# A change to a kernel

A Trainium2 kernel in raw Bass. Each change is traced through the code before it is run; then its result is given, and at the end why.

## The inputs

From the reference program:

~~~python
kernel_name = 'mk_adj_preln_d2_adj_r2_13f6dd'
~~~

The reference program's inputs, by name, type and shape:

~~~text
x: float32 [2048, 512]
adj: float32 [2048, 2048]
L0_gnn_adj_scaling_factor: float32 []
L0_gnn_weight: float32 [512, 512]
L0_gnn_wgt_alpha: float32 []
L0_gnn_act_alpha: float32 []
L0_gnn_act_alpha2: float32 []
~~~

## The kernel

This version passes the check below. Parts that the changes do not touch are left out, as marked.

~~~python
import numpy as np
import concourse.bass as bass
from concourse import mybir
from contextlib import ExitStack
P = 128
N = 2048
D = 512
T = N // P
KD = D // P
W = N // 2
# ... lines 11 to 29 stand in the diff
    ds = bass.ds
    ctx = ExitStack()
    with ctx:
        def sb(name, cols, dt=f32):
            return ctx.enter_context(nc.sbuf_tensor(name, [P, cols], dt))
        def pb(name, cols, dt=f32):
            return ctx.enter_context(nc.psum_tensor(name, [P, cols], dt))
        def sem(name):
            return ctx.enter_context(nc.semaphore(name))
        at = sb("at", T * PAIR, f16)
        feat = sb("feat", T * D)
        featp = feat[:, :].bitcast(f16)
        small = sb("small", T * D, f16)
        a_in = sb("a_in", 4 * W)
        zp = a_in[:, :].bitcast(f16)
# ... lines 45 to 51 stand in the diff
        scal = sb("scal", 4)
# ... lines 53 to 59 stand in the diff
        pause = sb("pause", 1)
        var = sb("var", 2 * T)
        inv = sb("inv", 2 * T)
        nt1 = sb("nt1", 2 * T)
        nt2 = sb("nt2", 2 * T)
        rowsum = sb("rowsum", UNITS)
        mask = sb("mask", T)
        rd = sb("rd", T)
        shift = sb("shift", T)
        cz = sb("cz", T)
        wstat = sb("wstat", 4)
        colp = sb("colp", UNITS * B)
        late_shift = sb("late_shift", T)
        cols = sb("cols", T)
        def late(tile, off, cols, dt):
            v = at[:, tile * PAIR + off:tile * PAIR + off + cols * (2 if dt == f32 else 1)]
            return v.bitcast(f32) if dt == f32 else v
        w_raw = late(14, 0, KD * D, f32)
        w_int = late(13, 0, KD * D, f16)
        hq = [late(13, 2048 + 1024 * k, 2 * D, f16) for k in range(2)]
        xq = [late(12, 2048 * k, 2 * D, f32) for k in range(2)]
        sq = [late(11, 2048 * k, 2 * D, f32) for k in range(2)]
        hT = [late(10, 1024 * k, 2 * D, f16) for k in range(2)]
        ps_a = pb("ps_a", 2 * D)
        ps_b = pb("ps_b", 2 * D)
        ps_p = pb("ps_p", 2 * D)
        ps_h = pb("ps_h", D)
        ps_m = pb("ps_m", D)
# ... lines 88 to 99 stand in the diff
            return ps_p[:, (r % 2) * D:(r % 2 + 1) * D]
        scal_in = sem("scal_in")
# ... lines 102 to 114 stand in the diff
        wst_ps = sem("wst_ps")
        w_scaled = sem("w_scaled")
        w_ready = sem("w_ready")
# ... lines 118 to 131 stand in the diff
        athi = sem("athi")
        atlo = sem("atlo")
        prod_done = sem("prod_done")
# ... lines 135 to 137 left out
        late_ready = sem("late_ready")
# ... lines 139 to 141 left out
        slo = sem("slo")
# ... lines 143 to 149 left out
        x_tiles = x.rearrange("(t p) d -> p t d", p=P)
        out_tiles = out.rearrange("(t p) d -> p t d", p=P)
# ... lines 152 to 169 stand in the diff
            return split[:, (2 * k + lo) * W:(2 * k + lo + 1) * W]
        def at_half(r, lo, h):
            return at[:, r * PAIR + lo * N + h * W:r * PAIR + lo * N + (h + 1) * W]
        def at_block(r, lo, j):
            return at[:, ds(r * PAIR + lo * N + j * P, P)]
        def at_across(h, lo, j):
            return at4[:, B * h:B * (h + 1), lo, j * P:(j + 1) * P]
        def g_part(t, lo):
            return featp[:, ds(t * 2 * D + lo * D, D)]
        def z_part(j, lo):
            if j < B:
# ... lines 181 to 195 stand in the diff
                  .then_inc(arr_sem(u), 16)
            def rows_again(u):
                sp.wait_ge(turned, before(u) + 1)
                sp.wait_ge(rs_done, before(u) + 1)
                rows(u)
            def store_x1(t):
                sp.wait_ge(x1_ready, t + 1)
# ... lines 203 to 227 stand in the diff
            for k in range(4):
                for t in range(4 * k, 4 * k + 4):
                    sp.wait_ge(x1_stored[t], 16)
                sp.dma_start(feat3[:, 4 * k:4 * k + 4, :], out_tiles[:, 4 * k:4 * k + 4, :]).then_inc(x1_back[k], 16)
            for t in range(T):
                sp.wait_ge(y_out, t + 1)
                sp.dma_start(out_tiles[:, t:t + 1, :], feat3[:, t:t + 1, :]).then_inc(out_stored, 16)
            sp.wait_ge(out_stored, 16 * T)
        @block.gpsimd
        def _(pool):
            nc.gpsimd.memset(mean_of[:, :], 1.0 / P).then_inc(consts, 1)
            nc.gpsimd.memset(ident32[:, :], 0.0).then_inc(consts, 1)
            pool.wait_ge(consts, 2)
            nc.gpsimd.affine_select(out=ident32[:, :], in_=ident32[:, :], compare_op=ALU.not_equal, fill=1.0,
# ... lines 242 to 274 stand in the diff
                  .then_inc(athi, 1)
            def normalise(n):
                if 2 * n in GROUPS:
                    act.wait_ge(shift_ready, GROUPS.index(2 * n) + 1)
                if n >= 2:
                    act.wait_ge(hq_ready, n - 1)
                for t in (2 * n, 2 * n + 1):
                    last = nc.scalar.activation(xq[n % 2][:, (t % 2) * D:(t % 2 + 1) * D], feat[:, t * D:(t + 1) * D],
                                                ACT.Relu, bias=shift[:, t:t + 1], scale=rd[:, t:t + 1])
                last.then_inc(xn_ready, 1)
# ... lines 285 to 350 stand in the diff
                act.wait_ge(x1_stored[t], 16)
                act.wait_ge(gt_ready, t + 1)
# ... lines 353 to 360 stand in the diff
                    act.wait_ge(half_used, used(v - 2))
                nc.scalar.activation(part(v % 2, 0), sum_in(v), ACT.Copy).then_inc(shi, 1)
# ... lines 363 to 389 stand in the diff
                z_hi(t)
        @block.vector
        def _(dve):
            count = [0]
            def link(ins, fill=None):
                ins.then_inc(chain, 1)
                count[0] += 1
# ... lines 397 to 412 stand in the diff
                if t % 2 == 0:
                    dve.wait_ge(x_in[t // 2], 16)
                return nc.vector.bn_stats(stats(t), feat[:, t * D:(t + 1) * D])
            def aggr(n, fill=None):
                for t in (2 * n, 2 * n + 1):
                    last = nc.vector.bn_aggr(mv[:, 2 * t:2 * t + 2], stats(t))
# ... lines 419 to 457 stand in the diff
                                               at_half(u // 2, 0, u % 2), ALU.mult, ALU.subtract).then_inc(atlo, 1)
            for k in range(KD):
                if k % 2 == 0:
                    dve.wait_ge(w_in[k // 2], 16)
                last = nc.vector.bn_stats(st[:, 6 * k:6 * k + 6], w_raw[:, k * D:(k + 1) * D])
            link(last)
            nc.vector.bn_aggr(wstat[:, 0:2], st[:, 0:6 * KD]).then_inc(wst_ready, 1)
            bn(0)
            dve.wait_ge(wst_ready, 1)
            dve.wait_ge(wst_ps, 1)
            link(nc.vector.tensor_tensor(wstat[:, 2:3], wstat[:, 0:1], ps_m[:, 0:1], ALU.subtract))
            nc.vector.scalar_tensor_tensor(wstat[:, 3:4], wstat[:, 2:3], wstat[:, 2:3], wstat[:, 1:2],
# ... lines 470 to 532 stand in the diff
                nc.vector.scalar_tensor_tensor(xr, l0_bank(r), c_out, xr, ALU.mult, ALU.add).then_inc(x1_ready, 1)
# ... lines 534 to 554 stand in the diff
                link(nc.vector.scalar_tensor_tensor(rd[:, a:b], inv[:, T + a:T + b], SG, inv[:, a:b],
# ... lines 556 to 579 stand in the diff
                                        ALU.subtract).then_inc(g_ready, 1)
            def sum_unit(v):
# ... lines 582 to 588 stand in the diff
                    link(last)
                    diag = u[:, (j % B) * P:(j % B + 1) * P]
                    last = nc.vector.scalar_tensor_tensor(diag, ident[:, :], 2 * SA, diag, ALU.mult, ALU.add)
                last.then_inc(sum_ready, 1)
            def sum_lo(v):
                dve.wait_ge(shi, v + 1)
                nc.vector.tensor_tensor(part(v % 2, 1), sum_in(v), part(v % 2, 0), ALU.subtract).then_inc(slo, 1)
            def z_lo(t):
# ... lines 597 to 630 stand in the diff
                    sum_unit(v + 1)
                sum_lo(v)
            for t in range(B, T):
                z_lo(t)
            for t in range(T):
# ... lines 636 to 638 left out
                nc.vector.scalar_tensor_tensor(xr, BANK[t % 2], 1.0 / (SA * SZ), xr, ALU.mult, ALU.add)\
                  .then_inc(y_out, 1)
        @block.tensor
        def _(pe):
            pe.wait_ge(consts, 4)
            for n, col in enumerate((0, 3)):
                pe.wait_ge(wst_ready, n + 1)
                nc.tensor.matmul(ps_m[:, n:n + 1], mean_of[:, :], wstat[:, col:col + 1], start=True, stop=True)\
# ... lines 647 to 673 stand in the diff
                last.then_inc(hT_ps, 1)
            def turn(u):
# ... lines 676 to 683 stand in the diff
                last.then_inc(turned, 1)
            def layer0(r, js):
                if js[0] == 0:
                    if 2 <= r < 14:
                        pe.wait_ge(x1_ready, r - 1)
                    pe.wait_ge(atlo, 2 * r + 2)
                for j in js:
                    if r == 0 and j % 2 == 0:
                        pe.wait_ge(sq_ready, j // 2 + 1)
                    for lo in range(2):
                        last = nc.tensor.matmul(l0_bank(r), at_block(r, lo, j), small[:, j * D:(j + 1) * D],
# ... lines 695 to 752 stand in the diff
                                pe.wait_ge(atlo, UNITS)
                            if t >= 4:
# ... lines 755 to 757 left out
                    for lo, g_lo in ((0, 0), (0, 1), (1, 0)):
                        last = nc.tensor.matmul(BANK[t], part(k, lo)[:, t * P:(t + 1) * P], g_part(j, g_lo),
                                                start=(first and lo + g_lo == 0), stop=False)
                last.then_inc(half_used, 1)
            def second_last(h, k, j, v):
                pe.wait_ge(slo, v + 1)
                if h == 0:
                    pe.wait_ge(g_ready, j + 1)
                for t in range(B):
# ... lines 767 to 769 left out
                    last.then_inc(z_ps, 1)
# ... lines 771 to 781 left out
            def third(c, n, first):
                t = 2 * c + n
                if first:
                    pe.wait_ge(z_ready, B + n + 1)
# ... lines 786 to 793 left out
                last.then_inc(y_done, 1)
# ... lines 795 to 816 left out
~~~

## The check

Each version is built for the chip and then run in the instruction-level simulator with its race detector on. The run must end, and the outputs must be finite and agree with the reference within bounds. A version can fail by a data race, a semaphore race, a deadlock, NaN or inf, wrong values, a read of memory that it has not written, or a refusal by the build. The simulator fills memory that was never written with NaN and refuses most reads of bytes that still belong to an earlier tile.

## Change 1, to the kernel above

~~~diff
--- before.py
+++ after.py
@@ -11,19 +11,18 @@
 B = W // P
 UNITS = 2 * T
 PAIR = 2 * N
-RING = 6
-EARLY = 6
-AHEAD = 14
+RING = 4
+AHEAD = 12
 ACT_LEVELS = 2 ** 4 - 1
 WGT_LEVELS = 2 ** 3 - 1
 SA = 256.0
 SG = 256.0
 SZ = 32.0
-GROUPS = (0, 2, 6, 10, T)
-LATE_GROUPS = (0, 13, 15, T)
+GROUPS = (0, 2, 4, 8, 12, T)
+LATE_GROUPS = (0, 13, T)
+LATE_SUMS = (2, 3)
 MAGIC = 1.5 * 2.0 ** 23
 EPS = 1e-5
-ACT_COPIES = 4
 def gnn_kernel(nc, x, adj, adj_scale, weight, wgt_alpha, act_alpha, act_alpha2, out):
     f32, f16 = mybir.dt.float32, mybir.dt.float16
     ALU, ACT, AXIS = mybir.AluOpType, mybir.ActivationFunctionType, mybir.AxisListType
@@ -45,7 +44,6 @@
         split = sb("split", 2 * 2 * W, f16)
         splitf = split[:, :].bitcast(f32)
         tmp = sb("tmp", 2 * D)
-        junk = tmp[:, 0:D].bitcast(f16)
         ident = sb("ident", P, f16)
         ident32 = sb("ident32", P)
         mean_of = sb("mean_of", P)
@@ -53,7 +51,7 @@
         rec = sb("rec", 4)
         cst = sb("cst", 8)
         c_act, c_sup, c_out, c_wgt = cst[:, 0:1], cst[:, 1:2], cst[:, 2:3], cst[:, 3:4]
-        pos_magic, b_wgt = cst[:, 4:5], cst[:, 5:6]
+        b_wgt = cst[:, 4:5]
         st = sb("st", 8 * 6)
         mv = sb("mv", T * 2)
         mv3 = mv[:, :].rearrange("p (t two) -> p t two", two=2)
@@ -88,12 +86,12 @@
         BANK = [ps_a[:, 0:D], ps_a[:, D:2 * D], ps_b[:, 0:D], ps_b[:, D:2 * D], ps_h[:, :], ps_m[:, :],
                 ps_p[:, 0:D], ps_p[:, D:2 * D]]
         def turn_bank(u):
-            return ps_a if u < EARLY or u % 2 == 0 else ps_b
+            return ps_p if u < 2 else ps_b if u % 2 == 0 else ps_a
         def turn_before(u):
-            return u if u <= EARLY else u - 1
+            return 0 if u in (0, 2) else u - 1 if u > 3 else 1 if u == 1 else 0
         hT_ps_bank = [ps_h[:, :].bitcast(f16), ps_m[:, :].bitcast(f16)]
-        def sup_bank(t):
-            return ps_b[:, (t % 2) * D:(t % 2 + 1) * D]
+        def sup_banks(m):
+            return ps_b if m % 2 == 0 else ps_a
         def l0_bank(r):
             if r >= 14:
                 return (ps_h, ps_m)[r - 14][:, :]
@@ -102,13 +100,13 @@
         w_in = [sem("w_in0"), sem("w_in1")]
         x_in = [sem(f"x_in{n}") for n in range(T // 2)]
         a_arr = [sem(f"a_arr{k}") for k in range(AHEAD)]
+        s_pre = [sem(f"s_pre{k}") for k in range(2)]
         s_arr = [sem(f"s_arr{k}") for k in range(4)]
         x1_stored = [sem(f"x1_stored{t}") for t in range(T)]
         x1_back = [sem(f"x1_back{k}") for k in range(4)]
         out_stored = sem("out_stored")
         consts = sem("consts")
         chain = sem("chain")
-        magic_set = sem("magic_set")
         var_ready = sem("var_ready")
         sd_ready = sem("sd_ready")
         wst_ready = sem("wst_ready")
@@ -118,14 +116,12 @@
         c_wgt_ready = sem("c_wgt_ready")
         shift_ready = sem("shift_ready")
         xn_ready = sem("xn_ready")
-        xq_ready = sem("xq_ready")
         hq_ready = sem("hq_ready")
         hT_ps = sem("hT_ps")
         hT_ready = sem("hT_ready")
-        hT_moved = sem("hT_moved")
         sup_ps = sem("sup_ps")
         sup_out = sem("sup_out")
-        sup_clamped = sem("sup_clamped")
+        sup_rounded = sem("sup_rounded")
         sq_ready = sem("sq_ready")
         turned = sem("turned")
         rs_done = sem("rs_done")
@@ -152,18 +148,22 @@
         feat3 = feat[:, :].rearrange("p (t d) -> p t d", d=D)
         at4 = at[:, :].rearrange("p (r two i) -> p r two i", two=2, i=N)
         def unit_in(u):
-            if EARLY <= u < AHEAD:
-                tile = (15, 9, 8, 7)[(u - EARLY) // 2]
-                return late(tile, u % 2 * 2 * W, W, f32)
-            k = u % RING if u < EARLY else (u - AHEAD) % RING
-            return a_in[:, k * W:(k + 1) * W] if k < 4 else splitf[:, (k - 4) * W:(k - 3) * W]
+            if RING <= u < AHEAD:
+                return late((9, 8, 7, 15)[(u - RING) // 2], u % 2 * 2 * W, W, f32)
+            return a_in[:, (u % RING) * W:(u % RING + 1) * W]
         def before(u):
             return u - AHEAD if u < AHEAD + RING else u - RING
-        SLOT = (2, 3, 0, 1)
-        LAST_USER = [max(u for u in range(AHEAD, UNITS) if (u - AHEAD) % RING == k) for k in SLOT]
         def sum_in(v):
-            k = SLOT[v % 4]
+            if v == 0:
+                return splitf[:, W:2 * W]
+            if v == 1:
+                return tmp[:, :]
+            k = (v - 2) % 4
             return a_in[:, k * W:(k + 1) * W]
+        def sum_arrival(v):
+            return s_pre[v] if v < 2 else s_arr[(v - 2) % 4]
+        def sum_arrivals(v):
+            return 16 if v < 2 else 16 * ((v - 2) // 4 + 1)
         def used(v):
             return v - v // T + 1
         def part(k, lo):
@@ -181,15 +181,14 @@
                 return small[:, (2 * j + lo) * D:(2 * j + lo + 1) * D]
             return zp[:, (2 * (j - B) + lo) * D:(2 * (j - B) + lo + 1) * D]
         def arr_sem(u):
-            return a_arr[u] if u < AHEAD else a_arr[(u - AHEAD) % RING]
+            return a_arr[u] if u < AHEAD else a_arr[u % RING]
+        TURNS = {r: [2 * r + 4, 2 * r + 5] for r in range(4, T - 2)}
+        TURNS.update({1: [4, 5, 6], 2: [7, 8], 3: [9, 10, 11]})
         def arrivals(u):
             return 16 if u < AHEAD else 16 * ((u - AHEAD) // RING + 2)
         @block.sync
         def _(sp):
-            for h in range(2):
-                sp.dma_start(w_raw[:, 2 * h * D:2 * (h + 1) * D].rearrange("p (k d) -> p k d", d=D),
-                             weight.rearrange("(k p) d -> p k d", p=P)[:, 2 * h:2 * h + 2, :]).then_inc(w_in[h], 16)
-            for n in range(T // 2):
+            def load_x(n):
                 sp.dma_start(feat3[:, 2 * n:2 * n + 2, :], x_tiles[:, 2 * n:2 * n + 2, :]).then_inc(x_in[n], 16)
             def rows(u):
                 sp.dma_start(unit_in(u), adj[(u // 2) * P:(u // 2 + 1) * P, (u % 2) * W:(u % 2 + 1) * W])\
@@ -203,25 +202,34 @@
                 sp.dma_start(out_tiles[:, t:t + 1, :], feat3[:, t:t + 1, :]).then_inc(x1_stored[t], 16)
             def sums(v):
                 h, j = v // T, v % T
-                sp.dma_start(sum_in(v), adj[j * P:(j + 1) * P, h * W:(h + 1) * W]).then_inc(s_arr[v % 4], 16)
-            def first_sums(v, last_user):
-                sp.wait_ge(turned, last_user + 1)
-                sp.wait_ge(rs_done, last_user + 1)
-                sums(v)
-            for u in range(AHEAD):
+                sp.dma_start(sum_in(v), adj[j * P:(j + 1) * P, h * W:(h + 1) * W]).then_inc(sum_arrival(v), 16)
+            for h in range(2):
+                sp.dma_start(w_raw[:, 2 * h * D:2 * (h + 1) * D].rearrange("p (k d) -> p k d", d=D),
+                             weight.rearrange("(k p) d -> p k d", p=P)[:, 2 * h:2 * h + 2, :]).then_inc(w_in[h], 16)
+            for n in range(4):
+                load_x(n)
+            rows(0)
+            rows(1)
+            for n in range(4, T // 2):
+                load_x(n)
+            for u in range(2, AHEAD):
                 rows(u)
+            sums(0)
+            sums(1)
             for u in range(AHEAD, UNITS):
                 rows_again(u)
-                if u % 2 and u >= 17:
-                    store_x1((u - 17) // 2)
-            for t in range(8, 12):
-                store_x1(t)
-            for v in range(4):
-                first_sums(v, LAST_USER[v])
+                if u % 2 and u >= 13:
+                    store_x1((u - 13) // 2)
+            store_x1(10)
+            for v in range(2, 6):
+                sp.wait_ge(turned, UNITS - 6 + v + 1)
+                sp.wait_ge(rs_done, UNITS - 6 + v + 1)
+                sums(v)
+            store_x1(11)
             store_x1(12)
-            for v in range(4, UNITS):
-                if v in (4, 5, 6):
-                    store_x1(v + 9)
+            for v in range(6, UNITS):
+                if v in (6, 7, 8):
+                    store_x1(v + 7)
                 sp.wait_ge(slo, v - 3)
                 sums(v)
             sp.wait_ge(z_ps, 2 * B)
@@ -242,33 +250,21 @@
                                     base=0, pattern=[[-1, P]], channel_multiplier=1).then_inc(consts, 1)
             pool.wait_ge(consts, 3)
             nc.gpsimd.tensor_copy(ident[:, :], ident32[:, :]).then_inc(consts, 1)
-            def rows_out(n):
-                pool.wait_ge(xq_ready, n + 1)
-                if n >= 2:
-                    pool.wait_ge(hT_ps, n - 1)
-                nc.gpsimd.tensor_scalar(hq[n % 2], xq[n % 2], -MAGIC, 1.0, ALU.add, ALU.mult).then_inc(hq_ready, 1)
-            def support_out(m):
-                pool.wait_ge(sup_clamped, m + 1)
-                nc.gpsimd.tensor_scalar(small[:, 2 * m * D:2 * (m + 1) * D], sq[m % 2], -MAGIC, 1.0,
-                                        ALU.add, ALU.mult).then_inc(sq_ready, 1)
-            for n in range(T // 2):
-                rows_out(n)
-                if n >= 3:
-                    support_out(n - 3)
-            for m in range(T // 2 - 3, T // 2):
-                support_out(m)
         @block.scalar
         def _(act):
-            for n, v in enumerate((adj_scale, wgt_alpha, act_alpha, act_alpha2)):
+            for n, v in ((2, act_alpha), (1, wgt_alpha), (3, act_alpha2), (0, adj_scale)):
                 act.dma_start(scal[:, n:n + 1], v.partition_broadcast(P)).then_inc(scal_in, 16)
             def root(n, a, b):
                 act.wait_ge(var_ready, n)
                 nc.scalar.activation(nt1[:, a:b], var[:, a:b], ACT.Sqrt).then_inc(sd_ready, 1)
+            def group_root(g):
+                root(g + 1, GROUPS[g] + (g > 0), GROUPS[g + 1] + 1)
+            def late_sqrt(g):
+                root(6 + g, 0 if g == 0 else T + LATE_GROUPS[g], T + LATE_GROUPS[g + 1])
             def row_sum(u):
                 act.wait_ge(arr_sem(u), arrivals(u))
-                if u:
-                    act.wait_ge(rs_done, u)
-                nc.scalar.activation(junk, unit_in(u), ACT.Copy, accum_out=rowsum[:, u:u + 1]).then_inc(rs_done, 1)
+                act.wait_ge(turned, u + 1)
+                nc.scalar.activation(unit_in(u), unit_in(u), ACT.Copy, accum_out=rowsum[:, u:u + 1]).then_inc(rs_done, 1)
             def hi_turned(u):
                 act.wait_ge(turned, u + 1)
                 nc.scalar.activation(at_half(u // 2, 0, u % 2), turn_bank(u)[:, :], ACT.Copy, scale=SA)\
@@ -285,66 +281,23 @@
             def copy_transposes(m):
                 act.wait_ge(hT_ps, m + 1)
                 if m >= 2:
-                    act.wait_ge(sup_ps, 2 * (m - 1))
-                nc.scalar.activation(hT[m % 2], hT_ps_bank[m % 2], ACT.Copy).then_inc(hT_ready, 1)
+                    act.wait_ge(sup_ps, m - 1)
+                nc.scalar.activation(hT[m % 2], hT_ps_bank[m % 2], ACT.Relu, scale=-1.0).then_inc(hT_ready, 1)
             def scale_support(m):
-                for t in (2 * m, 2 * m + 1):
-                    act.wait_ge(sup_ps, t + 1)
-                    if m >= 2:
-                        act.wait_ge(sq_ready, m - 1)
-                    nc.scalar.activation(sq[m % 2][:, (t % 2) * D:(t % 2 + 1) * D], sup_bank(t), ACT.Identity,
-                                         bias=pos_magic, scale=c_sup).then_inc(sup_out, 1)
-            def group_root(g):
-                root(g + 1, GROUPS[g] + (g > 0), GROUPS[g + 1] + 1)
-            act.wait_ge(magic_set, 1)
-            group_root(0)
-            normalise(0)
-            act.wait_ge(c_wgt_ready, 1)
-            for h in range(2):
+                act.wait_ge(sup_ps, m + 1)
+                if m >= 2:
+                    act.wait_ge(sup_rounded, m - 1)
+                nc.scalar.activation(sq[m % 2], sup_banks(m)[:, :], ACT.Relu, scale=c_sup).then_inc(sup_out, 1)
+            def scale_weights(h):
+                act.wait_ge(c_wgt_ready, 1)
                 half = w_raw[:, 2 * h * D:2 * (h + 1) * D]
                 nc.scalar.activation(half, half, ACT.Identity, bias=b_wgt, scale=c_wgt).then_inc(w_scaled, 1)
-                if h == 0:
-                    group_root(1)
-            copy_transposes(0)
-            normalise(1)
-            normalise(2)
-            group_root(2)
-            copy_transposes(1)
-            scale_support(0)
-            normalise(3)
-            hi_turned(0)
-            copy_transposes(2)
-            scale_support(1)
-            normalise(4)
-            group_root(3)
-            hi_turned(1)
-            copy_transposes(3)
-            scale_support(2)
-            normalise(5)
-            hi_turned(2)
-            scale_support(3)
-            normalise(6)
-            hi_turned(3)
-            scale_support(4)
-            normalise(7)
-            hi_turned(4)
-            scale_support(5)
-            hi_turned(5)
-            scale_support(6)
-            scale_support(7)
-            for u in range(EARLY, UNITS):
-                if u < 2 * EARLY:
-                    row_sum(2 * (u - EARLY))
-                    row_sum(2 * (u - EARLY) + 1)
-                else:
-                    row_sum(u)
-                hi_turned(u)
-            def late_root(g):
-                root(5 + g, 0 if g == 0 else T + LATE_GROUPS[g], T + LATE_GROUPS[g + 1])
             def g_tile(t):
-                act.wait_ge(late_ready, 1 + (t >= LATE_GROUPS[1]) + (t >= LATE_GROUPS[2]))
+                act.wait_ge(late_ready, 1 + (t >= LATE_GROUPS[1]))
                 if t >= 2:
                     act.wait_ge(g_ready, t - 1)
+                else:
+                    act.wait_ge(slo, 2)
                 nc.scalar.activation(tmp[:, (t % 2) * D:(t % 2 + 1) * D], feat[:, t * D:(t + 1) * D], ACT.Relu,
                                      bias=late_shift[:, t:t + 1], scale=rd[:, t:t + 1]).then_inc(gt_ready, 1)
             def g_hi(t):
@@ -353,8 +306,6 @@
                 nc.scalar.activation(g_part(t, 0), tmp[:, (t % 2) * D:(t % 2 + 1) * D], ACT.Copy).then_inc(ghi, 1)
             def sum_hi(v):
                 act.wait_ge(sum_ready, v + 1)
-                if v == 0:
-                    act.wait_ge(turned, UNITS)
                 if v >= 2 and (v - 2) % T == T - 1:
                     act.wait_ge(z_ps, B * ((v - 2) // T + 1))
                 elif v >= 2:
@@ -363,27 +314,60 @@
             def z_hi(t):
                 act.wait_ge(z_ps, t + 1)
                 nc.scalar.activation(z_part(t, 0), BANK[t % B], ACT.Copy, scale=cz[:, t:t + 1]).then_inc(zhi, 1)
-            late_root(0)
+            group_root(0)
+            normalise(0)
+            scale_weights(0)
+            group_root(1)
+            scale_weights(1)
+            normalise(1)
+            copy_transposes(0)
+            group_root(2)
+            copy_transposes(1)
+            normalise(2)
+            scale_support(0)
+            hi_turned(0)
+            normalise(3)
+            copy_transposes(2)
+            group_root(3)
+            scale_support(1)
+            hi_turned(1)
+            copy_transposes(3)
+            for n in range(4, T // 2):
+                if n == 5:
+                    group_root(4)
+                normalise(n)
+                scale_support(n - 2)
+                copy_transposes(n)
+            scale_support(T // 2 - 2)
+            scale_support(T // 2 - 1)
+            hi_turned(2)
+            hi_turned(3)
+            for u in range(4, UNITS):
+                hi_turned(u)
+                if u < 8:
+                    row_sum(2 * u - 8)
+                    row_sum(2 * u - 7)
+                else:
+                    row_sum(u)
+                if u == 22:
+                    sum_hi(0)
+                if u == 26:
+                    sum_hi(1)
+            late_sqrt(0)
             g_tile(0)
-            sum_hi(0)
             g_hi(0)
             g_tile(1)
-            sum_hi(1)
             g_hi(1)
-            late_root(1)
-            g_tile(2)
-            g_hi(2)
-            late_root(2)
+            late_sqrt(1)
             for v in range(2, T):
-                if v + 1 < T:
-                    g_tile(v + 1)
+                g_tile(v)
                 sum_hi(v)
-                if v + 1 < T:
-                    g_hi(v + 1)
+                g_hi(v)
             sum_hi(T)
+            for t in range(B - 1):
+                z_hi(t)
             sum_hi(T + 1)
-            for t in range(B):
-                z_hi(t)
+            z_hi(B - 1)
             for v in range(T + 2, UNITS):
                 sum_hi(v)
             for t in range(B, T):
@@ -397,16 +381,13 @@
                 if fill:
                     fill()
                 dve.wait_ge(chain, count[0])
-            def newton(n, a, b, fill=()):
-                fill = list(fill) + [None] * (5 - len(fill))
-                s = (lambda t: t[:, a:b])
+            def rsqrt(n, s, fill=()):
+                fill = list(fill) + [None] * (4 - len(fill))
                 dve.wait_ge(sd_ready, n)
                 link(nc.vector.reciprocal(s(inv), s(nt1)), fill[0])
                 link(nc.vector.tensor_tensor(s(nt2), s(inv), s(inv), ALU.mult), fill[1])
                 link(nc.vector.tensor_tensor(s(nt2), s(nt2), s(var), ALU.mult), fill[2])
                 link(nc.vector.tensor_scalar(s(nt2), s(nt2), -0.5, 1.5, ALU.mult, ALU.add), fill[3])
-                link(nc.vector.tensor_tensor(s(inv), s(inv), s(nt2), ALU.mult), fill[4])
-            nc.vector.memset(pos_magic, MAGIC).then_inc(magic_set, 1)
             def stats(t):
                 return st[:, 24 + 6 * (t % 4):30 + 6 * (t % 4)]
             def bn(t):
@@ -419,39 +400,46 @@
                 link(last, fill)
             def group_var(a, b):
                 nc.vector.tensor_scalar(var[:, a + 1:b + 1], mv3[:, a:b, 1], EPS, None, ALU.add).then_inc(var_ready, 1)
-            def group_scale(n, a, b, fill=()):
+            def group_scale(n, fill=()):
+                a, b = GROUPS[n], GROUPS[n + 1]
                 skip = 1 if a else 0
-                newton(n, a + skip, b + 1, fill[:5])
-                link(nc.vector.tensor_scalar(rd[:, a:b], inv[:, a + 1:b + 1], c_act, None, ALU.mult),
-                     fill[5] if len(fill) > 5 else None)
-                nc.vector.scalar_tensor_tensor(shift[:, a:b], mv3[:, a:b, 0], -1.0, rd[:, a:b],
-                                               ALU.mult, ALU.mult).then_inc(shift_ready, 1)
+                fill = list(fill) + [None] * (6 - len(fill))
+                rsqrt(n + 1, lambda t: t[:, a + skip:b + 1], fill[:4])
+                link(nc.vector.scalar_tensor_tensor(rd[:, a:b], inv[:, a + 1:b + 1], c_act, nt2[:, a + 1:b + 1],
+                                                    ALU.mult, ALU.mult), fill[4])
+                link(nc.vector.scalar_tensor_tensor(shift[:, a:b], mv3[:, a:b, 0], -1.0, rd[:, a:b],
+                                                    ALU.mult, ALU.mult), fill[5])
+                nc.vector.tensor_scalar(shift[:, a:b], shift[:, a:b], float(ACT_LEVELS), None, ALU.add)\
+                  .then_inc(shift_ready, 1)
             def quantise(n):
                 dve.wait_ge(xn_ready, n + 1)
-                nc.vector.tensor_scalar(xq[n % 2], xq[n % 2], float(ACT_LEVELS), MAGIC, ALU.min, ALU.add)\
-                  .then_inc(xq_ready, 1)
-            def copy_transposes(m):
-                dve.wait_ge(hT_ps, m + 1)
-                dve.wait_ge(sup_ps, 2 * (m - 1))
-                nc.vector.tensor_copy(hT[m % 2], hT_ps_bank[m % 2]).then_inc(hT_moved, 1)
+                if n >= 2:
+                    dve.wait_ge(hT_ps, n - 1)
+                nc.vector.tensor_scalar(hq[n % 2], xq[n % 2], -(MAGIC + ACT_LEVELS), MAGIC, ALU.add, ALU.add)\
+                  .then_inc(hq_ready, 1)
+            def round_support(m):
+                dve.wait_ge(sup_out, m + 1)
+                nc.vector.tensor_scalar(small[:, 2 * m * D:2 * (m + 1) * D], sq[m % 2], MAGIC, -MAGIC,
+                                        ALU.add, ALU.add).then_inc(sup_rounded, 1)
             def clip_support(m):
-                dve.wait_ge(sup_out, 2 * m + 2)
-                nc.vector.tensor_scalar(sq[m % 2], sq[m % 2], MAGIC, MAGIC + ACT_LEVELS, ALU.max, ALU.min)\
-                  .then_inc(sup_clamped, 1)
+                dve.wait_ge(sup_rounded, m + 1)
+                both = small[:, 2 * m * D:2 * (m + 1) * D]
+                nc.vector.tensor_scalar(both, both, float(ACT_LEVELS), None, ALU.min).then_inc(sq_ready, 1)
             def round_weights(h):
-                half = w_raw[:, 2 * h * D:2 * (h + 1) * D]
                 dve.wait_ge(w_scaled, h + 1)
-                return nc.vector.tensor_scalar(half, half, MAGIC, MAGIC + WGT_LEVELS, ALU.add, ALU.min)
+                return nc.vector.tensor_scalar(w_int[:, 2 * h * D:2 * (h + 1) * D], w_raw[:, 2 * h * D:2 * (h + 1) * D],
+                                               MAGIC, -MAGIC, ALU.add, ALU.add)
             def weights_out(h):
-                nc.vector.tensor_scalar(w_int[:, 2 * h * D:2 * (h + 1) * D], w_raw[:, 2 * h * D:2 * (h + 1) * D],
-                                        MAGIC - WGT_LEVELS, -MAGIC, ALU.max, ALU.add).then_inc(w_ready, 1)
+                half = w_int[:, 2 * h * D:2 * (h + 1) * D]
+                nc.vector.tensor_scalar(half, half, float(WGT_LEVELS), float(-WGT_LEVELS), ALU.min, ALU.max)\
+                  .then_inc(w_ready, 1)
             def column_sum(u):
                 dve.wait_ge(athi, u + 1)
                 nc.vector.tensor_reduce(colp[:, u * B:(u + 1) * B],
                                         turn_bank(u)[:, :].rearrange("p (b i) -> p b i", i=P), AXIS.X, ALU.add)
             def column_sum_late(u):
                 both = at4[:, u // 2, :, (u % 2) * W:(u % 2 + 1) * W].rearrange("p two (b i) -> p b two i", i=P)
-                nc.vector.tensor_reduce(colp[:, u * B:(u + 1) * B], both, AXIS.XY, ALU.add)
+                return nc.vector.tensor_reduce(colp[:, u * B:(u + 1) * B], both, AXIS.XY, ALU.add)
             def lo_turned(u):
                 dve.wait_ge(athi, u + 1)
                 nc.vector.scalar_tensor_tensor(at_half(u // 2, 1, u % 2), turn_bank(u)[:, :], SA,
@@ -470,63 +458,71 @@
                                            ALU.mult, ALU.add).then_inc(wst_ready, 1)
             link(bn(1))
             aggr(0)
+            dve.wait_ge(scal_in, 64)
+            nc.vector.reciprocal(rec[:, :], scal[:, :])
             dve.wait_ge(wst_ps, 2)
             nc.vector.tensor_scalar(var[:, 0:1], ps_m[:, 1:2], float(D * D) / float(D * D - 1), None, ALU.mult)
             group_var(GROUPS[0], GROUPS[1])
-            dve.wait_ge(scal_in, 64)
-            link(nc.vector.reciprocal(rec[:, :], scal[:, :]), lambda: bn(2))
             def scales():
-                nc.vector.tensor_scalar(c_act, rec[:, 2:3], float(ACT_LEVELS), None, ALU.mult)
+                nc.vector.tensor_scalar(c_act, rec[:, 2:3], -float(ACT_LEVELS), None, ALU.mult)
                 nc.vector.tensor_scalar(c_sup, scal[:, 2:3], scal[:, 1:2], 1.0 / WGT_LEVELS, ALU.mult, ALU.mult)
+            def more_scales():
                 nc.vector.tensor_scalar(c_out, rec[:, 0:1], scal[:, 0:1], scal[:, 3:4], ALU.mult, ALU.mult)
-            def more_scales():
+            def weights_scale():
+                link(nc.vector.tensor_tensor(inv[:, 0:1], inv[:, 0:1], nt2[:, 0:1], ALU.mult))
+                link(nc.vector.tensor_scalar(c_wgt, inv[:, 0:1], rec[:, 1:2], float(WGT_LEVELS), ALU.mult, ALU.mult))
+                nc.vector.tensor_scalar(b_wgt, ps_m[:, 0:1], c_wgt, -1.0, ALU.mult, ALU.mult).then_inc(c_wgt_ready, 1)
+            def last_scales():
                 nc.vector.tensor_scalar(c_sup, c_sup, rec[:, 3:4], None, ALU.mult)
                 nc.vector.tensor_scalar(c_out, c_out, 1.0 / (ACT_LEVELS * SA), None, ALU.mult)
-            def weights_scale():
-                nc.vector.tensor_scalar(c_wgt, inv[:, 0:1], rec[:, 1:2], float(WGT_LEVELS), ALU.mult, ALU.mult)
-            group_scale(1, GROUPS[0], GROUPS[1], [scales, None, more_scales, None, None, weights_scale])
+            group_scale(0, [scales, more_scales])
+            weights_scale()
+            last_scales()
+            bn(2)
             link(bn(3))
-            nc.vector.tensor_scalar(b_wgt, ps_m[:, 0:1], c_wgt, -1.0, ALU.mult, ALU.mult).then_inc(c_wgt_ready, 1)
-            aggr(1, lambda: bn(4))
-            link(bn(5))
-            aggr(2)
+            aggr(1)
             group_var(GROUPS[1], GROUPS[2])
             quantise(0)
-            group_scale(2, GROUPS[1], GROUPS[2], [lambda: round_weights(0), lambda: round_weights(1)])
+            group_scale(1)
+            link(round_weights(0), lambda: bn(4))
             weights_out(0)
+            link(round_weights(1), lambda: bn(5))
             weights_out(1)
-            bn(6)
+            quantise(1)
+            aggr(2, lambda: bn(6))
             link(bn(7))
-            quantise(1)
-            aggr(3, lambda: bn(8))
-            link(bn(9))
-            aggr(4)
+            aggr(3)
             group_var(GROUPS[2], GROUPS[3])
+            group_scale(2, [lambda: bn(8), None, lambda: bn(9)])
             quantise(2)
-            group_scale(3, GROUPS[2], GROUPS[3], [lambda: bn(10), None, lambda: bn(11)])
-            clip_support(0)
-            aggr(5, lambda: bn(12))
-            link(bn(13))
+            round_support(0)
+            aggr(4, lambda: clip_support(0))
+            bn(10)
             quantise(3)
+            link(bn(11))
+            aggr(5)
+            group_var(GROUPS[3], GROUPS[4])
+            lo_turned(0)
+            round_support(1)
+            group_scale(3, [lambda: bn(12), lambda: clip_support(1), lambda: bn(13)])
+            lo_turned(1)
+            quantise(4)
             aggr(6, lambda: bn(14))
             link(bn(15))
-            aggr(7)
-            group_var(GROUPS[3], GROUPS[4])
-            lo_turned(0)
-            clip_support(1)
-            quantise(4)
-            group_scale(4, GROUPS[3], GROUPS[4])
-            lo_turned(1)
-            for n in range(ACT_COPIES + 1, T // 2):
+            aggr(7, lambda: round_support(2))
+            group_var(GROUPS[4], GROUPS[5])
+            clip_support(2)
+            group_scale(4)
+            quantise(5)
+            for n in range(6, T // 2):
+                round_support(n - 3)
+                quantise(n)
                 clip_support(n - 3)
-                quantise(n)
-                copy_transposes(n - 1)
-                lo_turned(n - 3)
-            copy_transposes(T // 2 - 1)
-            clip_support(5)
-            lo_turned(5)
-            clip_support(6)
-            clip_support(7)
+            for m in range(T // 2 - 3, T // 2):
+                round_support(m)
+                clip_support(m)
+            lo_turned(2)
+            lo_turned(3)
             def x1_tile(r):
                 dve.wait_ge(prod_done, r + 1)
                 xr = feat[:, r * D:(r + 1) * D]
@@ -534,21 +530,18 @@
                 dve.wait_ge(x1_ready, r + 1)
                 link(nc.vector.bn_stats(stats(r), xr))
                 nc.vector.bn_aggr(mv[:, 2 * r:2 * r + 2], stats(r))
-            for r in range(12):
-                column_sum(2 * r + EARLY)
-                lo_turned(2 * r + EARLY)
-                x1_tile(r)
-                if r < EARLY:
-                    column_sum_late(r)
-                column_sum(2 * r + EARLY + 1)
-                lo_turned(2 * r + EARLY + 1)
+            def turned_out(u):
+                column_sum(u)
+                lo_turned(u)
             def late_var(g):
                 a, b = LATE_GROUPS[g], LATE_GROUPS[g + 1]
                 link(nc.vector.memset(pause[:, :], 0.0))
                 nc.vector.tensor_scalar(var[:, T + a:T + b], mv3[:, a:b, 1], EPS, None, ALU.add).then_inc(var_ready, 1)
             def late_scale(g):
                 a, b = LATE_GROUPS[g], LATE_GROUPS[g + 1]
-                newton(5 + g, 0 if g == 0 else T + a, T + b)
+                first = 0 if g == 0 else T + a
+                rsqrt(6 + g, lambda t: t[:, first:T + b])
+                link(nc.vector.tensor_tensor(inv[:, first:T + b], inv[:, first:T + b], nt2[:, first:T + b], ALU.mult))
                 if g == 0:
                     link(nc.vector.tensor_tensor(inv[:, 0:T], inv[:, 0:T], mask[:, :], ALU.mult))
                     nc.vector.tensor_scalar(cz[:, :], inv[:, 0:T], 0.5 * SZ / (SA * SG), None, ALU.mult)
@@ -556,24 +549,6 @@
                                                     ALU.mult, ALU.mult))
                 nc.vector.scalar_tensor_tensor(late_shift[:, a:b], mv3[:, a:b, 0], -1.0, rd[:, a:b],
                                                ALU.mult, ALU.mult).then_inc(late_ready, 1)
-            link(nc.vector.memset(pause[:, :], 0.0))
-            link(nc.vector.tensor_scalar(colp[:, 0:EARLY * B], colp[:, 0:EARLY * B], 1.0 / SA, None, ALU.mult))
-            column_sum(30)
-            lo_turned(30)
-            x1_tile(12)
-            column_sum(31)
-            lo_turned(31)
-            rs3 = rowsum[:, :].rearrange("p (t two) -> p t two", two=2)
-            link(nc.vector.memset(pause[:, :], 0.0))
-            nc.vector.tensor_reduce(cols[:, :], colp[:, :].rearrange("p (r t) -> p t r", t=T), AXIS.X, ALU.add)
-            dve.wait_ge(rs_done, UNITS)
-            link(nc.vector.tensor_tensor(nt2[:, 0:T], rs3[:, :, 0], rs3[:, :, 1], ALU.add))
-            link(nc.vector.tensor_tensor(nt2[:, 0:T], nt2[:, 0:T], cols[:, :], ALU.add))
-            link(nc.vector.tensor_scalar(nt2[:, 0:T], nt2[:, 0:T], 0.5, 1.0, ALU.mult, ALU.add))
-            link(nc.vector.tensor_scalar(mask[:, :], nt2[:, 0:T], 0.0, None, ALU.is_gt))
-            nc.vector.tensor_scalar(var[:, 0:T], nt2[:, 0:T], 1e-30, None, ALU.max)
-            late_var(0)
-            late_scale(0)
             def g_low(t):
                 dve.wait_ge(ghi, t + 1)
                 nc.vector.tensor_tensor(g_part(t, 1), tmp[:, (t % 2) * D:(t % 2 + 1) * D], g_part(t, 0),
@@ -582,7 +557,7 @@
                 h, j = v // T, v % T
                 u = sum_in(v)
                 u3 = u.rearrange("p (t i) -> p t i", i=P)
-                dve.wait_ge(s_arr[v % 4], 16 * (v // 4 + 1))
+                dve.wait_ge(sum_arrival(v), sum_arrivals(v))
                 link(nc.vector.scalar_tensor_tensor(u3, u3, SA, at_across(h, 0, j), ALU.mult, ALU.add))
                 last = nc.vector.tensor_tensor(u3, u3, at_across(h, 1, j), ALU.add)
                 if j // B == h:
@@ -597,34 +572,58 @@
                 dve.wait_ge(zhi, t + 1)
                 nc.vector.scalar_tensor_tensor(z_part(t, 1), BANK[t % B], cz[:, t:t + 1], z_part(t, 0),
                                                ALU.mult, ALU.subtract).then_inc(z_ready, 1)
-            sum_unit(0)
+            for r in range(1, 14):
+                now = TURNS[r]
+                turned_out(now[0])
+                x1_tile(r - 1)
+                for u in now[1:]:
+                    turned_out(u)
+                if r in LATE_SUMS:
+                    column_sum_late(r)
+                if r == 8:
+                    sum_unit(0)
+                if r == 9:
+                    sum_lo(0)
+                if r == 10:
+                    sum_unit(1)
+                if r == 11:
+                    sum_lo(1)
+            a, b = LATE_SUMS[0] * B, (LATE_SUMS[-1] + 1) * B
+            link(nc.vector.memset(pause[:, :], 0.0))
+            link(nc.vector.tensor_scalar(colp[:, a:b], colp[:, a:b], 1.0 / SA, None, ALU.mult))
+            nc.vector.tensor_reduce(cols[:, :], colp[:, :].rearrange("p (r t) -> p t r", t=T), AXIS.X, ALU.add)
+            rs3 = rowsum[:, :].rearrange("p (t two) -> p t two", two=2)
+            dve.wait_ge(rs_done, UNITS)
+            link(nc.vector.tensor_tensor(nt2[:, 0:T], rs3[:, :, 0], rs3[:, :, 1], ALU.add))
+            link(nc.vector.tensor_tensor(nt2[:, 0:T], nt2[:, 0:T], cols[:, :], ALU.add))
+            link(nc.vector.tensor_scalar(nt2[:, 0:T], nt2[:, 0:T], 0.5, 1.0, ALU.mult, ALU.add))
+            link(nc.vector.tensor_scalar(mask[:, :], nt2[:, 0:T], 0.0, None, ALU.is_gt))
+            nc.vector.tensor_scalar(var[:, 0:T], nt2[:, 0:T], 1e-30, None, ALU.max)
+            late_var(0)
+            late_scale(0)
             x1_tile(13)
-            sum_lo(0)
             g_low(0)
-            sum_unit(1)
+            sum_unit(2)
+            g_low(1)
             x1_tile(14)
+            sum_unit(3)
+            x1_tile(15)
             late_var(1)
-            sum_lo(1)
-            g_low(1)
             late_scale(1)
-            sum_unit(2)
-            x1_tile(15)
-            late_var(2)
+            sum_lo(2)
             g_low(2)
-            late_scale(2)
-            sum_lo(2)
-            g_low(3)
             for v in range(3, T):
-                sum_unit(v)
+                if v + 1 < T:
+                    sum_unit(v + 1)
                 sum_lo(v)
-                if v + 1 < T:
-                    g_low(v + 1)
+                g_low(v)
             sum_unit(T)
             sum_unit(T + 1)
             sum_lo(T)
+            for t in range(B - 1):
+                z_lo(t)
             sum_lo(T + 1)
-            for t in range(B):
-                z_lo(t)
+            z_lo(B - 1)
             sum_unit(T + 2)
             for v in range(T + 2, UNITS):
                 if v + 1 < UNITS:
@@ -647,27 +646,23 @@
                   .then_inc(wst_ps, 1)
             def keep_warm(products):
                 for _ in range(products):
-                    nc.tensor.matmul(ps_p[:, D:D + P], mean_of[:, :], mean_of[:, :], start=True, stop=True)
-            def wait_copied(m):
-                if m < ACT_COPIES:
-                    pe.wait_ge(hT_ready, m + 1)
-                else:
-                    pe.wait_ge(hT_moved, m - ACT_COPIES + 1)
+                    nc.tensor.matmul(ps_a[:, D:D + P], mean_of[:, :], mean_of[:, :], start=True, stop=True)
             def support(m):
-                wait_copied(m)
-                for t in (2 * m, 2 * m + 1):
-                    if t >= 2:
-                        pe.wait_ge(sup_out, t - 1)
+                pe.wait_ge(hT_ready, m + 1)
+                if m >= 2:
+                    pe.wait_ge(sup_out, m - 1)
+                for t in range(2):
                     for k in range(KD):
-                        last = nc.tensor.matmul(sup_bank(t), hT[m % 2][:, ((t % 2) * KD + k) * P:((t % 2) * KD + k + 1) * P],
+                        last = nc.tensor.matmul(sup_banks(m)[:, t * D:(t + 1) * D],
+                                                hT[m % 2][:, (t * KD + k) * P:(t * KD + k + 1) * P],
                                                 w_int[:, k * D:(k + 1) * D], start=(k == 0), stop=(k == KD - 1))
-                    last.then_inc(sup_ps, 1)
+                last.then_inc(sup_ps, 1)
             def transpose_rows(n):
                 pe.wait_ge(hq_ready, n + 1)
                 if n == 1:
                     pe.wait_ge(c_wgt_ready, 1)
                 if n >= 2:
-                    wait_copied(n - 2)
+                    pe.wait_ge(hT_ready, n - 1)
                 for k in range(2 * KD):
                     last = nc.tensor.transpose(hT_ps_bank[n % 2][:, k * P:(k + 1) * P], hq[n % 2][:, k * P:(k + 1) * P],
                                                ident[:, :])
@@ -676,8 +671,8 @@
                 pe.wait_ge(arr_sem(u), arrivals(u))
                 if turn_before(u):
                     pe.wait_ge(atlo, turn_before(u))
-                if u == EARLY + 1:
-                    pe.wait_ge(sup_out, T)
+                if u in (2, 3):
+                    pe.wait_ge(sup_out, T // 2 - 3 + u)
                 for k in range(B):
                     last = nc.tensor.transpose(turn_bank(u)[:, k * P:(k + 1) * P], unit_in(u)[:, k * P:(k + 1) * P],
                                                ident32[:, :])
@@ -695,58 +690,52 @@
                                                 start=(j == 0 and lo == 0), stop=(j == T - 1 and lo == 1))
                 if js[-1] == T - 1:
                     last.then_inc(prod_done, 1)
-            keep_warm(26)
+            keep_warm(14)
             transpose_rows(0)
-            keep_warm(8)
+            keep_warm(4)
+            transpose_rows(1)
             pe.wait_ge(w_ready, 2)
             support(0)
-            transpose_rows(1)
-            keep_warm(3)
-            support(1)
             turn(0)
             transpose_rows(2)
-            keep_warm(3)
-            support(2)
+            support(1)
             turn(1)
             transpose_rows(3)
-            keep_warm(2)
+            support(2)
+            transpose_rows(4)
             support(3)
+            transpose_rows(5)
+            layer0(0, [0, 1])
+            support(4)
+            transpose_rows(6)
+            layer0(0, [2, 3])
+            support(5)
+            transpose_rows(7)
+            layer0(0, [4, 5])
+            support(6)
+            layer0(0, [6, 7])
+            support(7)
+            layer0(0, [8, 9])
             turn(2)
-            transpose_rows(4)
-            support(4)
+            layer0(0, [10, 11])
             turn(3)
-            layer0(0, [0, 1])
-            transpose_rows(5)
-            support(5)
-            turn(4)
-            layer0(0, [2, 3])
-            transpose_rows(6)
-            support(6)
-            turn(5)
-            layer0(0, [4, 5])
-            transpose_rows(7)
-            support(7)
-            layer0(0, [6, 7])
-            layer0(0, [8, 9])
-            layer0(0, [10, 11])
-            layer0(0, [12, 13])
-            layer0(0, [14, 15])
-            turn(EARLY)
-            layer0(1, list(range(B)))
-            turn(EARLY + 1)
-            layer0(1, list(range(B, T)))
-            for r in range(2, 14):
-                turn(2 * r + EARLY - 2)
-                layer0(r, list(range(B)))
-                turn(2 * r + EARLY - 1)
-                layer0(r, list(range(B, T)))
+            layer0(0, [12, 13, 14, 15])
+            for r in range(1, 14):
+                now = TURNS[r]
+                turn(now[0])
+                layer0(r, list(range(0, 4)))
+                turn(now[1])
+                layer0(r, list(range(4, 10)))
+                if len(now) > 2:
+                    turn(now[2])
+                layer0(r, list(range(10, T)))
             layer0(14, list(range(T)))
             layer0(15, list(range(T)))
             def second(h, first, k, j, v):
                 pe.wait_ge(slo, v + 1)
                 if h == 0:
                     pe.wait_ge(g_ready, j + 1)
-                for t in range(B):
+                for t in (0, 1, 2, 3, 6, 7, 4, 5) if first and h == 0 else range(B):
                     if first:
                         if h == 0:
                             if t == 0:
~~~

### Trace

1. The hunks, in order.
 - Constants: `RING` 6→4, `AHEAD` 14→12, new `GROUPS`, `LATE_GROUPS`, `LATE_SUMS = (2, 3)`; `EARLY` and `ACT_COPIES` go.
 - Buffers: `junk` and `pos_magic` go; `b_wgt` moves to `cst[:, 4:5]`.
 - PSUM: `turn_bank` uses ps_p for u<2, then ps_b for even and ps_a for odd u; `sup_banks` uses ps_b and ps_a.
 - Semaphores: `s_pre` and `sup_rounded` are added; `magic_set`, `xq_ready`, `hT_moved` and `sup_clamped` go.
 - Input slots: `unit_in`, `sum_in` (splitf, tmp, then a_in), `arr_sem`, `TURNS`.
 - Sync queue: order of loads, rows, sums and stores.
 - GpSimd: both rounding helpers go.
 - ScalarE: relu forms, `row_sum` in place, new order.
 - VectorE: `rsqrt`, `quantise`, `round_support`, `clip_support`, weights, column sums, new order.
 - TensorE: `support`, `turn` and `layer0` order.

2. Adjacency ring. `before(u)` gives 12→0, 15→3, 16→12, 31→27. Slots are `u % RING`, so 12 reuses slot 0, last held by unit 0. `rows_again` waits `turned` and `rs_done` at `before(u) + 1`. `row_sum(u)` now rewrites its own unit, after `act.wait_ge(turned, u + 1)`, so the transpose has read it first. `a_arr[u % 4]` reaches 32 for u=12 and 48 for u=16, as `arrivals` states. This closes.

3. Late slots. Units 4 to 11 lie in tiles 9, 8, 7, 15 of `at`. Tile 7 is overwritten first, by `hi_turned(14)`. ScalarE has by then issued `row_sum(8)` and `row_sum(9)` (u=8 and u=9 of its loop), those waited for the transposes, and the wait of `hi_turned(14)` for `turned` 15 shows them complete, through `atlo` 13 and `athi` 13 of the later `hi_turned(12)`. Tile 11 (`sq`) is overwritten at u=22, long after `scale_support(7)`. No early overwrite.

4. Turn banks. `turn_before` gives 0→0, 1→1, 2→0, 3→0, 4→3, 5→4, 31→30. Turn 1 reuses ps_p after `atlo` 1. Turns 2 and 3 enter ps_b and ps_a after `sup_out` 7 and 8, which are the reads of m=6 (ps_b) and m=7 (ps_a). Turn 4 reuses ps_b after `atlo` 3, the last read of unit 2. Do `l0_bank(0)` and `l0_bank(1)` collide with units 0 and 1 in ps_p? `pe.wait_ge(atlo, 2 * r + 2)` demands 2 before row 0, so both units have left. This closes.

5. Prelude order, tested for a cycle. `quantise(1)` waits for `xn_ready` 2; `normalise(1)` waits for `shift_ready` 2 from `group_scale(1)`, issued earlier. `normalise(2)` needs `shift_ready` 3, and `group_scale(2)` precedes `quantise(2)`. `lo_turned(0)` needs `athi` 1; `hi_turned(0)` follows `scale_support(0)`, whose `support(0)` precedes `turn(0)`. `turn(1)` needs `atlo` 1, which needs nothing later on TensorE. `round_support(1)` needs `scale_support(1)`, behind `group_root(3)`, whose `group_var(GROUPS[3], GROUPS[4])` stands before it. No cycle here.

6. Main loop. At r=1 TensorE turns 4, 5, 6 while VectorE does `turned_out(4)`, `x1_tile(0)`, `turned_out(5)`, `turned_out(6)`; turn 6 needs `atlo` 5, which follows `prod_done` 1 only. At r=8 units 20, 21 and `sum_unit(0)`; ScalarE takes `sum_hi(0)` after u=22, VectorE `sum_lo(0)` at r=9. At r=13 units 30, 31 end it. Ordered.

7. First sums. `sum_in(0)` is the second half of `split`, the bytes of `part(1, *)`; `sum_hi(1)` writes there after `sum_ready` 2, and `sum_lo(0)` precedes `sum_unit(1)` in the VectorE FIFO. `sum_in(1)` is `tmp`; `g_tile(0)` waits `slo` 2. `sum_unit(0)` at r=8 reads from tiles 0 to 7, the even units 0 to 14, all turned by then. No finding.

8. Rounding. `hT` is Relu(-hq), with hq the rounded `xq - 15`; `xq` is Relu of 15 minus the scaled row, so the product is clipped at both ends. `c_act` is negative and `shift` gets +15: consistent. `c_sup` is positive given positive scales, so Relu serves as the lower clip.

9. Column sums. Who writes every column of `colp` before it is read? `colp` has `UNITS * B` = 256 columns, 8 per unit. The reader is `nc.vector.tensor_reduce(cols[:, :], colp[:, :].rearrange("p (r t) -> p t r", t=T), AXIS.X, ALU.add)`, over all 256.
 - `column_sum(u)` is called only from `turned_out(u)`. That is called on `now[0]` and `now[1:]` of `TURNS[r]`, r=1..13: 4,5,6; 7,8; 9,10,11; then 12 to 31. It writes columns 32 to 255.
 - `column_sum_late(r)` runs for `if r in LATE_SUMS`, so r=2 and r=3: columns 16 to 31.
 - Units 0 and 1: the prelude has bare `lo_turned(0)` and `lo_turned(1)`, and `lo_turned` writes only `at_half(u // 2, 1, u % 2)`. The old loop had `if r < EARLY: column_sum_late(r)`, which covered 0 to 5.
 Columns 0 to 15 therefore have no writer.

10. Could another line fill them? The VectorE lines still unseen (636 to 638) stand in the final output loop, after this reader. The scaling line touches `colp[:, a:b]` with a=16, b=32 only, which fits units 0 and 1 having been meant to be summed straight from PSUM. `colp` is its own `sb` allocation, with no alias printed. Nothing fills them.

11. Consequence. In the rearranged view, r=0 holds columns 0 to 15, one for each t, so all 16 sums in every partition take one unwritten word. The simulator holds NaN there. This is independent of schedule.

12. Remaining places, briefly. The `rsqrt` fills are independent of the chain they stand in. `weights_scale` finishes `inv[:, 0:1]` before `c_wgt`. The two semaphores of `s_pre` are used once each. No other fault appears.

13. Forecast: the certain fault is the reduction over `colp`, whose first 16 columns no instruction writes. It is first met at that read, as a use of never-written memory. No race or deadlock found stands before it.

Verdict before the run: it reads memory that it has not written, or goes out of bounds (chance of passing: 4 in 100).

### Result

The version failed with a data race.

~~~text
RaceCondition: Single-core race (core 0)
READ(st) without proper synchronization with prior op WRITE(st) which is DVE instruction #47, but this READ is only synchronized with DVE instructions through #46.
Prior Instruction I-856 : DVE BNStats out=[dt.float32@st_set+30:[[48, 128], [1, 6]]] in=[dt.float32@feat_set+2560:[[8192, 128], [1, 512]]] 
Current Instruction I-862 : DVE BNStatsAggregate out=[dt.float32@mv_set+10:[[32, 128], [1, 2]]] in=[dt.float32@st_set+30:[[48, 128], [1, 6]]]  update:S[chain]++1
~~~

## Trying a fix

The message puts a `bn_stats` that writes `st` at 30 from `feat` at 2560 (tile 5) against the `bn_aggr` that reads it into `mv` at 10. `link` issues its instruction, then its fill, and waits only for the instruction. So the change's `link(round_weights(1), lambda: bn(5))` leaves `bn(5)`, DVE #47, past the wait; `weights_out(1)` and `quantise(1)` wait for no later DVE work, and `aggr(2, ...)` reads it. The repair must put `bn(5)` before a counted instruction: issued ahead of `round_weights(1)`, it needs no new count. The other prelude fills holding `bn` have a later link before their `aggr`. Separately, step 9 holds: columns 0 to 15 of `colp` have no writer, so `column_sum(0)` and `column_sum(1)` go before their `lo_turned` calls.

~~~diff
--- before.py
+++ after.py
@@ -487,5 +487,6 @@
             link(round_weights(0), lambda: bn(4))
             weights_out(0)
-            link(round_weights(1), lambda: bn(5))
+            bn(5)
+            link(round_weights(1))
             weights_out(1)
             quantise(1)
@@ -503,7 +504,9 @@
             aggr(5)
             group_var(GROUPS[3], GROUPS[4])
+            column_sum(0)
             lo_turned(0)
             round_support(1)
             group_scale(3, [lambda: bn(12), lambda: clip_support(1), lambda: bn(13)])
+            column_sum(1)
             lo_turned(1)
             quantise(4)
~~~

The chain wait on `round_weights(1)` now covers `bn(5)` as well, with the same count, so `aggr(2)` reads finished statistics. The two column sums read `ps_p` after `athi` and before the `atlo` increment that releases it, and unscaled values fit, since only columns 16 to 31 are divided by `SA`. No new semaphore or storage is used. The remaining risk is a fault later in the long reordering, or one resting on left-out waits of the second product. Chance of passing: 72 in 100.

The patched version passed the check.

The run bears out the cause: with `bn(5)` ahead of `round_weights(1)`, the race is gone and none follows. The patch cures it by real order and gives up only the fill in that wait. No run showed the `colp` fault itself, and neither the reordering nor the two `column_sum` calls were tested alone. The patched version was not run on a chip. The try's "must" is too strict: by the code, an increment on `bn(5)` itself, awaited before `aggr(2)`, would order the read as well (not run).

## Why change 1 failed

The deciding rule, as the message shows it for VectorE: a later read on the same engine needs a wait that reaches the writer, or an explicit drain, and program order alone does not count. Before the change, `link(bn(5))` put the increment on that instruction itself, so its wait stood before `aggr(2)`.

On a chip, the Trainium skill's Vector engine page measured that one intervening DVE op removes such a stale read; here three intervene. Probably only the checker objects; `bn_stats` itself was not measured (not run).

The trace in hindsight. Step 5 fell short. Its orderings hold, but it treated the prelude only as a search for a cycle ("No cycle here") and never paired each `bn(t)` with the `aggr` that reads `stats(t)`. Step 12 then wrote "No other fault appears", and step 13 that no race stood before `colp`.

Steps 9 and 10 hold by the code: `colp` columns 0 to 15 have no writer in the failing version. Its run stopped at the race first, so that outcome is not run. The patched version writes those columns with `column_sum(0)` and `column_sum(1)`.

In step 6, `atlo` 5 comes from `turned_out(4)`, issued before `x1_tile(0)`, so it does not rest on the wait of `x1_tile(0)` for `prod_done` 1. The ordering closes.

To carry over. When VectorE work is reshuffled among fills of a helper that waits only on its main instruction, check for each fill that an increment on the fill itself, or on a later VectorE compute instruction, is waited for, or that an explicit drain stands, before the first read of what the fill wrote.
